# A change to a kernel

A Trainium2 kernel in raw Bass. Each change is traced through the code before it is run; then its result is given, and at the end why.

## The inputs

From the reference program:

~~~python
kernel_name = 'mk_perceiver_d4_seqx_r4_dc8f76'
~~~

The reference program's inputs, by name, type and shape:

~~~text
x: float32 [32, 64, 256]
ctx_1024: float32 [32, 256, 256]
mask_Bx1x1xS2_fk0: float32 [32, 1, 1, 256]
L0_xattn_Wq: float32 [256, 256]
L0_xattn_bq: float32 [256]
L0_xattn_Wk: float32 [256, 256]
L0_xattn_bk: float32 [256]
L0_xattn_Wv: float32 [256, 256]
L0_xattn_bv: float32 [256]
L0_xattn_Wo: float32 [256, 256]
L0_xattn_bo: float32 [256]
L0_attn_gamma: float32 [256]
L0_attn_beta: float32 [256]
L0_attn_Wqkv: float32 [256, 768]
L0_attn_Wout: float32 [256, 256]
L0_ffn_gW1: float32 [256, 256]
L0_ffn_gb1: float32 [256]
L0_ffn_gW2: float32 [8, 256]
L0_ffn_gb2: float32 [8]
L0_ffn_eW1: float32 [8, 1024, 256]
L0_ffn_eb1: float32 [8, 1024]
L0_ffn_eW2: float32 [8, 256, 1024]
L0_ffn_eb2: float32 [8, 256]
L1_xattn_ln_l_w: float32 [256]
L1_xattn_ln_l_b: float32 [256]
L1_xattn_ln_c_w: float32 [256]
L1_xattn_ln_c_b: float32 [256]
L1_xattn_Wq: float32 [256, 1024]
L1_xattn_Wkv: float32 [256, 2048]
L1_xattn_Wo: float32 [1024, 256]
L1_xattn_bo: float32 [256]
L1_attn_wq: float32 [256, 256]
L1_attn_wk: float32 [256, 256]
L1_attn_wv: float32 [256, 256]
L1_attn_wo: float32 [256, 256]
L1_attn_gn_w: float32 [256]
L1_attn_gn_b: float32 [256]
L1_ffn_Wg: float32 [256, 8]
L1_ffn_W_in: float32 [8, 256, 1024]
L1_ffn_W_out: float32 [8, 512, 256]
L2_attn_Wqkv: float32 [768, 256]
L2_attn_bqkv: float32 [768]
L2_attn_Wo: float32 [256, 256]
L2_attn_bo: float32 [256]
L2_attn_wq: float32 [16]
L2_attn_wk: float32 [16]
L2_ffn_tile_sigs: float32 [8, 32]
L2_ffn_W: float32 [8, 256, 256]
L2_ffn_b: float32 [8, 256]
L3_xattn_Wq: float32 [256, 256]
L3_xattn_bq: float32 [256]
L3_xattn_Wk: float32 [256, 256]
L3_xattn_bk: float32 [256]
L3_xattn_Wv: float32 [256, 256]
L3_xattn_bv: float32 [256]
L3_xattn_Wo: float32 [256, 256]
L3_xattn_bo: float32 [256]
L3_attn_W_zf: float32 [256, 128]
L3_attn_b_zf: float32 [128]
L3_attn_W_hf: float32 [256, 128]
L3_attn_b_hf: float32 [128]
L3_attn_W_zs: float32 [256, 128]
L3_attn_b_zs: float32 [128]
L3_attn_W_hs: float32 [256, 128]
L3_attn_b_hs: float32 [128]
L3_attn_W_g: float32 [256, 256]
L3_attn_b_g: float32 [256]
L3_ffn_w_gate: int32 [768, 256]
L3_ffn_w_up: int32 [768, 256]
L3_ffn_w_down: int32 [256, 768]
~~~

## The kernel

This version passes the check below. Parts that the changes do not touch are left out, as marked.

~~~python
import math
from contextlib import ExitStack, contextmanager
import concourse.bass as bass
from concourse import mybir
ALU = mybir.AluOpType
ACT = mybir.ActivationFunctionType
F32 = mybir.dt.float32
I32 = mybir.dt.int32
R32 = mybir.dt.float32r
AX_X = mybir.AxisListType.X
P = 128
BATCH = 32
SEQ = 64
DIM = 256
KC = DIM // P
TOKENS = BATCH * SEQ
# ... lines 17 to 19 left out
EPS = 1e-5
# ... lines 21 to 46 left out
class Chain:
    def __init__(self, eng, sem, base=0):
        self.eng, self.sem, self.base, self.n = eng, sem, base, 0
    def __call__(self, ins):
        self.n += 1
        ins.then_inc(self.sem, 1)
        self.eng.wait_ge(self.sem, self.base + self.n)
# ... lines 54 to 88 left out
class CrossWeights:
# ... lines 90 to 136 left out
    def prepare(self, pool):
        for u in range(2):
            pool.memset(self.V[u][:, :, :, :, :], 0.0 if self.OWN else 1.0).then_inc(self.s_set, 1)
        if self.OWN:
# ... lines 141 to 143 left out
            pool.tensor_tensor(self.WL[:, :, :], self.W[:, :, :], self.WH[:, :, :].bitcast(F32), ALU.subtract).then_inc(self.s_wl, 1)
            for b in range(2):
                pool.wait_ge(self.s_ct[b], 16)
                pool.tensor_copy(self.CH[b][:, :, :], self.CT[b][:, :, :]).then_inc(self.s_ch, 1)
                pool.wait_ge(self.s_ch, b + 1)
                pool.tensor_tensor(self.CL[b][:, :, :], self.CT[b][:, :, :], self.CH[b][:, :, :].bitcast(F32),
                                   ALU.subtract).then_inc(self.s_cl, 1)
            pool.wait_ge(self.s_w, 96)
            pool.tensor_copy(self.BVS[:, :, :], self.BV[:, :].unsqueeze(2).broadcast_to([P, KC, P])).then_inc(self.s_const, 1)
        else:
            pool.wait_ge(self.s_set, 2)
            for b in range(2):
                self.values(pool, b)
class ClippedWeights:
    GB = 4
    GT = 2 * GB
    INNER = HEADS * 64
    PIECES = [(c, q) for c in range(KC) for q in range(2)]
    def __init__(self, sb, sem, ctx, ln_w, ln_b, wkv, wo, bo):
        self.ln_w, self.ln_b, self.wkv, self.wo, self.bo = ln_w, ln_b, wkv, wo, bo
        self.groups = ctx.rearrange("(g b) (t p) d -> g p (b t) d", b=self.GB, p=P)
        self.WH, self.WL = sb("cc_wkv_high", [P, KC, 2 * self.INNER], R32), sb("cc_wkv_low", [P, KC, 2 * self.INNER], R32)
        self.RAW = [sb("cc_wkv_raw", [P, self.INNER]) for _ in range(2)]
        self.FIRST = sb("cc_first_rows", [P, self.GT, DIM])
        self.COL = sb("cc_columns", [P, 2, KC])
        self.stats = sb("cc_stats", [P, self.GT, 6])
        self.diff, self.mean, self.var = sb("cc_diff", [P, self.GT]), sb("cc_mean", [P, self.GT]), sb("cc_var", [P, self.GT])
        self.std = sb("cc_std", [P, self.GT])
        self.rstd = [sb("cc_rstd", [P, self.GT]) for _ in range(2)]
        self.shift = [sb("cc_shift", [P, self.GT]) for _ in range(2)]
        self.s_raw = [sem(f"raw_weights{u}_loaded") for u in range(2)]
        self.s_col, self.s_wh, self.s_wl = sem("columns_loaded"), sem("w_high_ready"), sem("w_low_ready")
        self.s_in = [sem(f"rows{u}_loaded") for u in range(2)]
        self.s_stat, self.s_d, self.s_var, self.s_std, self.s_sc = (sem("statistics_ready"), sem("dve_step"), sem("variances_ready"),
                                                                    sem("roots_ready"), sem("scales_ready"))
        self.s_norm = sem("rows_normed")
        self.ROWS = None
    def rows_of(self, g):
        return self.FIRST[:, :, :] if g == 0 else self.ROWS[:, g % 2, :, :]
    def load(self, sp):
        sp.dma_start(self.rows_of(0), self.groups[0]).then_inc(self.s_in[0], 16)
        sp.dma_start(self.COL[:, 0, :], self.ln_w).then_inc(self.s_col, 16)
        sp.dma_start(self.COL[:, 1, :], self.ln_b).then_inc(self.s_col, 16)
    def load_more(self, sp):
        for n, (c, q) in enumerate(self.PIECES):
            if n >= 2:
                sp.wait_ge(self.s_wl, n - 1)
            sp.dma_start(self.RAW[n % 2][:, :], self.wkv[c * P:(c + 1) * P, q * self.INNER:(q + 1) * self.INNER]).then_inc(self.s_raw[n % 2], 16)
    def prepare(self, pool):
        for n, (c, q) in enumerate(self.PIECES):
            cols = slice(q * self.INNER, (q + 1) * self.INNER)
            pool.wait_ge(self.s_raw[n % 2], 16 * (n // 2 + 1))
            pool.tensor_copy(self.WH[:, c, cols], self.RAW[n % 2][:, :]).then_inc(self.s_wh, 1)
            pool.wait_ge(self.s_wh, n + 1)
            pool.tensor_tensor(self.WL[:, c, cols], self.RAW[n % 2][:, :], self.WH[:, c, cols].bitcast(F32), ALU.subtract).then_inc(self.s_wl, 1)
        for b in range(self.GB):
            self.normalise(pool, b)
    def statistics(self, dve, g):
        stats, mean, diff, var = self.stats, self.mean, self.diff, self.var
        link = Chain(dve, self.s_d, g * 9)
        dve.wait_ge(self.s_in[g % 2], 16 * (g // 2 + 1))
        for t in range(self.GT):
            dve.bn_stats(stats[:, t, :], self.rows_of(g)[:, t, :]).then_inc(self.s_stat, 1)
        dve.wait_ge(self.s_stat, g * self.GT + self.GT)
        link(dve.tensor_tensor(mean[:, :], stats[:, :, 1], stats[:, :, 4], ALU.add))
        link(dve.tensor_scalar(mean[:, :], mean[:, :], 0.5, None, ALU.mult))
        link(dve.tensor_tensor(diff[:, :], stats[:, :, 1], stats[:, :, 4], ALU.subtract))
        link(dve.tensor_tensor(diff[:, :], diff[:, :], diff[:, :], ALU.mult))
        link(dve.tensor_scalar(diff[:, :], diff[:, :], DIM / 4.0, None, ALU.mult))
# ... lines 213 to 218 stand in the diff
    def scales(self, dve, g):
        rstd, shift = self.rstd[g % 2], self.shift[g % 2]
        link = Chain(dve, self.s_d, g * 9 + 7)
        dve.wait_ge(self.s_std, g + 1)
        if g >= 2:
            dve.wait_ge(self.s_norm, (g - 1) * self.GB)
        link(dve.reciprocal(rstd[:, :], self.std[:, :]))
        link(dve.tensor_tensor(shift[:, :], self.mean[:, :], rstd[:, :], ALU.mult))
        dve.tensor_scalar(shift[:, :], shift[:, :], -1.0, None, ALU.mult).then_inc(self.s_sc, 1)
    def normalise(self, pool, b):
        g, t = b // self.GB, (b % self.GB) * 2
        pool.wait_ge(self.s_sc, g + 1)
        for k in range(2):
            r = self.rows_of(g)[:, t + k, :]
            last = pool.tensor_scalar(r, r, self.rstd[g % 2][:, t + k:t + k + 1], self.shift[g % 2][:, t + k:t + k + 1], ALU.mult, ALU.add)
        last.then_inc(self.s_norm, 1)
class LinearWeights:
    def __init__(self, sb, sem, d):
        self.d = d
        self.W, self.WO = sb("la_wqkv", [P, KC, 3 * DIM]), sb("la_wout", [P, KC, DIM])
        self.SH = sb("la_same_head_and_heads", [P, P + 8])
        self.s_w = sem("weights_loaded")
    def load(self, sp):
        d = self.d
        sp.dma_start(self.W[:, :, :], rows_to_sbuf(d["L0_attn_Wqkv"])).then_inc(self.s_w, 16)
        sp.dma_start(self.WO[:, :, :], rows_to_sbuf(d["L0_attn_Wout"])).then_inc(self.s_w, 16)
        sp.dma_start(self.SH[:, 0:P], d["same_head"]).then_inc(self.s_w, 16)
        sp.dma_start(self.SH[:, P:P + 8], d["heads8"]).then_inc(self.s_w, 16)
class GateWeights:
    def __init__(self, sb, sem, d):
        self.d = d
        self.W1, self.B1 = sb("mg_w1", [P, KC, DIM]), sb("mg_b1", [P, KC])
        self.W2S, self.B2S = sb("mg_w2", [P, KC, 8]), sb("mg_b2", [1, 8])
        self.s_w = sem("weights_loaded")
    def load(self, sp):
        d = self.d
        sp.dma_start(self.W1[:, :, :], rows_to_sbuf(d["L0_ffn_gW1T"])).then_inc(self.s_w, 16)
        sp.dma_start(self.B1[:, :], d["L0_ffn_gb1_col"]).then_inc(self.s_w, 16)
        sp.dma_start(self.W2S[:, :, :], rows_to_sbuf(d["L0_ffn_gW2T"])).then_inc(self.s_w, 16)
        sp.dma_start(self.B2S[:, :], row(d["L0_ffn_gb2"])).then_inc(self.s_w, 16)
class PositionWeights:
    E, DFF = 8, 1024
    def __init__(self, sb, sem, d):
        self.d = d
        self.W1N, self.W2N = sb("mx_w1_by_input", [P, KC, self.E, P]), sb("mx_w2_by_hidden", [P, self.E, DIM])
        self.W1R, self.W2R = sb("mx_w1_expert_last", [P, KC, P, self.E]), sb("mx_w2_expert_last", [P, DIM, self.E])
        self.EB1, self.EB2 = sb("mx_b1", [P, self.DFF]), sb("mx_b2", [P, DIM])
        self.s_w1, self.s_w2, self.s_b = sem("w1_loaded"), sem("w2_loaded"), sem("biases_loaded")
        self.s_r1, self.s_r2 = sem("w1_reordered"), sem("w2_reordered")
    def load1(self, sp, ob):
        for c in range(KC):
            sp.dma_start(self.W1N[:, c, :, :], self.d["L0_ffn_eW1T"][:, c * P:(c + 1) * P, ob * P:(ob + 1) * P].rearrange(
                "e p o -> p e o")).then_inc(self.s_w1, 16)
    def load2(self, sp, ob):
        sp.dma_start(self.W2N[:, :, :], self.d["L0_ffn_eW2T"][:, ob * P:(ob + 1) * P, :].rearrange("e p d -> p e d")).then_inc(self.s_w2, 16)
    def load(self, sp):
        self.load1(sp, 0)
        self.load2(sp, 0)
        for r in range(4):
            sp.dma_start(self.EB1[32 * r:32 * r + self.E, :], self.d["L0_ffn_eb1"]).then_inc(self.s_b, 16)
            sp.dma_start(self.EB2[32 * r:32 * r + self.E, :], self.d["L0_ffn_eb2"]).then_inc(self.s_b, 16)
    def reorder1(self, pool, ob):
        pool.wait_ge(self.s_w1, 16 * KC * (ob + 1))
        for c in range(KC):
            last = pool.tensor_copy(self.W1R[:, c, :, :], self.W1N[:, c, :, :].rearrange("p e o -> p o e"))
        last.then_inc(self.s_r1, 1)
    def reorder2(self, pool, ob):
        pool.wait_ge(self.s_w2, 16 * (ob + 1))
        pool.tensor_copy(self.W2R[:, :, :], self.W2N[:, :, :].rearrange("p e d -> p d e")).then_inc(self.s_r2, 1)
# ... lines 288 to 310 left out
class HeadWeights:
# ... lines 312 to 322 left out
    def prepare(self, pool, c):
# ... lines 324 to 326 left out
        pool.tensor_tensor(self.WL[:, c, :], self.W[:, c, :], self.WH[:, c, :].bitcast(F32), ALU.subtract).then_inc(self.s_wl, 1)
# ... lines 328 to 420 left out
class GroupNorm:
# ... lines 422 to 424 left out
    def __init__(self, sb, sem, X, XNT, ident, ST, twice=False, affine=None, residual=False):
        self.X, self.XNT, self.ident, self.ST = X, XNT, ident, ST
        self.affine, self.residual, self.roots = affine, residual, 2 if twice else 1
        n = self.roots
# ... lines 429 to 442 left out
    def statistics(self, dve, i):
        dve.bn_stats(self.ST[:, i, :], self.X[:, i, :]).then_inc(self.s_st, 1)
        dve.wait_ge(self.s_st, i + 1)
        dve.bn_aggr(self.MV[:, i, :], self.ST[:, i, :]).then_inc(self.s_mv, 1)
    def guess(self, dve, g):
        n, t = self.roots, slice(g * self.GROUP, (g + 1) * self.GROUP)
        half, bits, root = self.half[:, t, :], self.bits[:, t, :], self.root[:, t, :]
        link = Chain(dve, self.s_dve, g * (n + 1))
        dve.wait_ge(self.s_mv, (g + 1) * self.GROUP)
        link(dve.tensor_scalar(half[:, :, 0], self.MV[:, t, 1], 0.5, 0.5 * EPS, ALU.mult, ALU.add))
        if n == 2:
            link(dve.tensor_scalar(half[:, :, 1], self.MV[:, t, 1], 0.5 * (1.0 + EPS), 0.5 * EPS * EPS, ALU.mult, ALU.add))
        link(dve.tensor_scalar(bits, half.bitcast(I32), 1, None, ALU.logical_shift_right))
        dve.tensor_scalar(root.bitcast(I32), bits, -1.0, float(self.MAGIC), ALU.mult, ALU.add).then_inc(self.s_guess, 1)
    def refine(self, eng, g):
        t = slice(g * self.GROUP, (g + 1) * self.GROUP)
        half, root, step, mean = self.half[:, t, :], self.root[:, t, :], self.step[:, t, :], self.MV[:, t, 0]
        shift, gain, back = self.shift[:, t], self.gain[:, t], self.back[:, t]
        link = Chain(eng, self.s_newton, g * (4 * self.STEPS + 1 + self.residual))
# ... lines 462 to 467 left out
        if self.residual:
            eng.tensor_scalar(gain, root[:, :, 0], 1.0, 1.0, ALU.mult, ALU.add)
            link(eng.tensor_tensor(back, mean, root[:, :, 0], ALU.mult))
            eng.tensor_scalar(back, back, -1.0, 0.0, ALU.mult, ALU.add)
        link(eng.tensor_tensor(shift, mean, root[:, :, self.roots - 1], ALU.mult))
        eng.tensor_scalar(shift, shift, -1.0, 0.0, ALU.mult, ALU.add).then_inc(self.s_scale, 1)
    def normalise(self, pool, u):
# ... lines 475 to 477 left out
        for k in range(2):
            i = 2 * u + k
            last = pool.tensor_scalar(self.XN[:, i % 4, :], self.X[:, i, :], self.root[:, i, self.roots - 1:self.roots], self.shift[:, i:i + 1],
# ... lines 481 to 506 left out
def layernorm_transposed(nc, X, XNT, ident, ST, twice=False, affine=None, residual=False, rows=None, by_position=False, fresh=False,
                         loads=(), prepare=None, logits=None):
    NU = TILES // 2
    with stage(nc) as (sb, ps, sem):
        XN = sb("ln_xn", [P, TILES, DIM]) if rows is None else rows
        diff, squared = sb("ln_diff", [P, TILES]), sb("ln_diff_squared", [P, TILES])
        twice_mean, mean, total = sb("ln_mean_sum", [P, TILES]), sb("ln_mean", [P, TILES]), sb("ln_square_sum", [P, TILES])
# ... lines 514 to 519 left out
        s_col, s_eps, s_st, s_d, s_var, s_std = (sem("ln_columns_loaded"), sem("ln_eps_set"), sem("ln_statistics_ready"), sem("ln_dve_step"),
# ... lines 521 to 524 left out
        with nc.Block() as block:
# ... lines 526 to 533 left out
            def _(pool):
                nc.gpsimd.memset(eps[:, :], EPS).then_inc(s_eps, 1)
# ... lines 536 to 538 left out
            def _(dve):
                link = Chain(dve, s_d)
                if fresh:
                    for t in range(TILES):
                        nc.vector.bn_stats(ST[:, t, :], X[:, t, :]).then_inc(s_st, 1)
                    dve.wait_ge(s_st, TILES)
                nc.vector.tensor_tensor(total[:, :], ST[:, :, 2], ST[:, :, 5], ALU.add)
                link(nc.vector.tensor_tensor(diff[:, :], ST[:, :, 1], ST[:, :, 4], ALU.subtract))
                link(nc.vector.scalar_tensor_tensor(squared[:, :], diff[:, :], DIM / 4.0, diff[:, :], ALU.mult, ALU.mult))
                nc.vector.tensor_tensor(total[:, :], total[:, :], squared[:, :], ALU.add).then_inc(s_var, 1)
                link(nc.vector.tensor_tensor(twice_mean[:, :], ST[:, :, 1], ST[:, :, 4], ALU.add))
                link(nc.vector.tensor_scalar(mean[:, :], twice_mean[:, :], 0.5, None, ALU.mult))
                dve.wait_ge(s_std, 1)
                if twice:
                    link(nc.vector.reciprocal(rstd[:, :], std[:, :]))
                    link(nc.vector.tensor_tensor(left[:, :], rstd[:, :], rstd[:, :], ALU.mult))
                    dve.wait_ge(s_var, 1)
                    nc.vector.tensor_tensor(left[:, :], left[:, :], total[:, :], ALU.mult).then_inc(s_var, 1)
# ... lines 557 to 562 left out
                for t in range(TILES):
                    nc.vector.tensor_scalar(XN[:, t, :], X[:, t, :], mean[:, t:t + 1], by[:, t:t + 1], ALU.subtract,
                                            ALU.mult).then_inc(s_norm, 1)
                if residual:
                    link(nc.vector.tensor_scalar(gain[:, :], rstd[:, :], 1.0, None, ALU.add))
                    link(nc.vector.scalar_tensor_tensor(shift[:, :], mean[:, :], -1.0, rstd[:, :], ALU.mult, ALU.mult))
# ... lines 569 to 583 left out
                    if logits and u >= 2:
                        pe.wait_ge(s_out, u - 1)
                        logits(pe, XNT, u - 2)
                if logits:
                    for u in range(NU - 2, NU):
                        pe.wait_ge(s_out, u + 1)
                        logits(pe, XNT, u)
            @block.scalar
            def _(act):
                act.wait_ge(s_eps, 1)
                nc.scalar.activation(std[:, 0:1], eps[:, 0:1], ACT.Sqrt).then_inc(s_warm, 1)
                act.wait_ge(s_warm, 1)
                act.wait_ge(s_var, 1)
                nc.scalar.activation(std[:, :], total[:, :], ACT.Sqrt, bias=eps[:, 0:1], scale=1.0 / DIM).then_inc(s_std, 1)
                if logits:
                    nc.scalar.activation(std2[:, 0:1], eps[:, 0:1], ACT.Exp)
                if twice:
                    act.wait_ge(s_var, 2)
                    nc.scalar.activation(std2[:, :], left[:, :], ACT.Sqrt, bias=eps[:, 0:1], scale=1.0 / DIM).then_inc(s_std, 1)
                if affine:
                    act.wait_ge(s_col, 32)
                for u in range(NU):
                    act.wait_ge(s_flip, u + 1)
                    cols = slice(2 * u * P, (2 * u + 2) * P)
                    got = flip[u % 4][:, :, :, :]
                    if affine:
                        for c in range(KC):
                            last = nc.scalar.activation(XNT[:, c, cols], got[:, c].rearrange("p k n -> p (k n)"), ACT.Identity,
                                                        bias=col[:, 1, c:c + 1], scale=col[:, 0, c:c + 1])
                    elif by_position:
                        last = nc.scalar.copy(XNT[:, :, :].rearrange("p c (s b) -> p c b s", b=BATCH)[:, :, 4 * u:4 * u + 4, :],
                                              got.rearrange("p c k (b s) -> p c (k b) s", b=2))
                    else:
                        last = nc.scalar.copy(XNT[:, :, cols], got.rearrange("p c k n -> p c (k n)"))
                    last.then_inc(s_out, 1)
def project_transposed(nc, XNT, dst, held, chunks, aside=None):
    TC = 512
    NT = TOKENS // TC
    with stage(nc) as (sb, ps, sem):
        W, B, s_w, s_b = held.W, held.B, held.s_w, held.s_b
        bias = held.bias
        WS = [sb("pj_w_part", [P, KC, chunks * P], R32) for _ in range(2)]
        XS = [sb("pj_x_part", [P, KC, 2, TC], R32) for _ in range(2)]
        out = [ps("pj_out", [P, TC]) for _ in range(4)]
        s_mm, s_st = sem("pj_multiplied"), sem("pj_stored")
        s_wh, s_wl, s_xh, s_xl = (sem("pj_w_high_ready"), sem("pj_w_low_ready"), sem("pj_x_high_ready"), sem("pj_x_low_ready"))
        jobs = [(t, m) for t in range(NT) for m in range(chunks)]
        with nc.Block() as block:
            if aside is not None and isinstance(aside, ClippedWeights):
                @block.sync
                def _(sp):
                    aside.load_more(sp)
            if aside is not None:
                @block.gpsimd
                def _(pool):
                    aside.prepare(pool)
            @block.scalar
            def _(act):
                def high_weights(m):
                    cols = slice(m * P, (m + 1) * P)
                    nc.scalar.copy(WS[0][:, :, cols], W[:, :, cols]).then_inc(s_wh, 1)
                def high_input(t):
                    if t >= 2:
                        act.wait_ge(s_mm, (t - 1) * chunks)
                    for c in range(KC):
                        nc.scalar.copy(XS[0][:, c, t % 2, :], XNT[:, c, t * TC:(t + 1) * TC]).then_inc(s_xh, 1)
                act.wait_ge(s_w, 16)
                high_weights(0)
                high_input(0)
# ... lines 653 to 661 stand in the diff
                keep_busy(nc, out[3][:, 0:P], XNT[:, 0, 0:P], 7)
                for n, (t, m) in enumerate(jobs):
                    if t == 0:
                        pe.wait_ge(s_wl, m + 1)
                    if n >= 4:
                        pe.wait_ge(s_st, n - 3)
                    for c in range(KC):
                        if m == 0:
                            pe.wait_ge(s_xl, KC * t + c + 1)
                        last = three_passes(nc, out[n % 4][:, :], [v[:, c, m * P:(m + 1) * P] for v in WS],
                                            [v[:, c, t % 2, :] for v in XS], c == 0, c == KC - 1)
                    last.then_inc(s_mm, 1)
            @block.vector
            def _(dve):
                def low_weights(m):
                    cols = slice(m * P, (m + 1) * P)
                    dve.wait_ge(s_wh, m + 1)
                    nc.vector.tensor_tensor(WS[1][:, :, cols], W[:, :, cols], WS[0][:, :, cols].bitcast(F32), ALU.subtract).then_inc(s_wl, 1)
                def low_input(t):
                    for c in range(KC):
                        dve.wait_ge(s_xh, KC * t + c + 1)
                        nc.vector.tensor_tensor(XS[1][:, c, t % 2, :], XNT[:, c, t * TC:(t + 1) * TC],
                                                XS[0][:, c, t % 2, :].bitcast(F32), ALU.subtract).then_inc(s_xl, 1)
                low_weights(0)
                low_input(0)
                for m in range(1, chunks):
                    low_weights(m)
                low_input(1)
                if bias is not None:
                    dve.wait_ge(s_b, 16)
                for n, (t, m) in enumerate(jobs):
                    dve.wait_ge(s_mm, n + 1)
                    cols = slice(t * TC, (t + 1) * TC)
                    if bias is not None:
                        last = nc.vector.tensor_scalar(dst[:, m, cols], out[n % 4][:, :], B[:, m:m + 1], None, ALU.add)
# ... lines 697 to 705 stand in the diff
def cross_attention(nc, X, ST, QT, ident, ones, held, norm, mask=None, loads=(), ahead=None):
    OWN = held.OWN
    NB = BATCH
    WAYS = 4 if OWN else 2
    GR, NR = KC, 4
    FILLS = []
    if OWN:
        FILLS += [("K", 0), ("V", 0), ("K", 1)]
    for b in range(NB):
        if OWN and b + 2 < NB:
            FILLS.append(("K", b + 2))
        if OWN and b + 1 < NB:
            FILLS.append(("V", b + 1))
    PLACE = {f: n for n, f in enumerate(FILLS)}
    with stage(nc) as (sb, ps, sem):
        NCT = held.NCT
        CT, V, S16, HALF = held.CT, held.V, held.S16, held.HALF
        KT = [sb("ca_kT", [P, KC, NKEY]) for _ in range(2)] if OWN else None
        QB = [sb("ca_q_spread", [P, GR, 2, SEQ]) for _ in range(2)]
        PR = [sb("ca_probs", [P, 8, NKEY]) for _ in range(2)]
        PT = [sb("ca_probsT", [P, 8, 2, P]) for _ in range(2)]
        nmax = [sb("ca_neg_max", [P, 8]) for _ in range(2)]
        sums = [sb("ca_sums", [P, 8]) for _ in range(2)]
        rinv = [sb("ca_inv_sums", [P, 8]) for _ in range(2)]
        RB = [sb("ca_inv_spread", [P, GR, NR, 2, 16]) for _ in range(2)]
        RT = sb("ca_inv_sumsT", [P, GR, SEQ])
        AT = [sb("ca_attendedT", [P, GR, P]) for _ in range(2)]
        PAR = sb("ca_head_parity", [P, 2])
        if OWN:
            WH, WL, CH, CL, WO, BO, BK, BVS = held.WH, held.WL, held.CH, held.CL, held.WO, held.BO, held.BK, held.BVS
            s_wl, s_ch, s_cl = held.s_wl, held.s_ch, held.s_cl
            BB = sb("ca_bias_rows", [P, DIM])
        else:
            s_cn, s_vr = held.s_cn, held.s_vr
        if mask is not None:
            MK = [sb("ca_mask", [P, NKEY]) for _ in range(2)]
            MB, MH = sb("ca_mask_scaled", [P, NKEY]), sb("ca_mask_high", [P, NKEY], R32)
            ML = sb("ca_mask_high_low_rows", [P, NKEY])
            MR = [sb("ca_mask_rows", [P, NKEY], R32) for _ in range(2)]
            ONE, LOW = sb("ca_ones", [P, P], R32), sb("ca_low_row", [P, 1])
        psS = ps("ca_scores", [P, NR, 512])
        psT = [ps("ca_probs_flipped", [P, 4, P]) for _ in range(2 if OWN else 3)]
        psA = ps("ca_shared", [P, 512]) if OWN else None
        psO = ps("ca_out", [P, 512])
        psA2 = psA[:, :].rearrange("p (a b) -> p a b", a=2) if OWN else None
        psW = psO[:, P:P + DIM]
        NORM = {b: 2 * (b // 8 - 1) + (b % 8 == 5) for b in range(8, NB) if b % 8 in (3, 5)}
        TURN = {b + 2: u for b, u in NORM.items()}
        s_w, s_set, s_const, s_ct = held.s_w, held.s_set, held.s_const, held.s_ct
        s_bias, s_bb, s_xb = sem("bias_rows_summed"), sem("bias_rows_ready"), sem("x_biased")
        s_mk = [sem(f"mask{u}_loaded") for u in range(2)]
        s_mb, s_ml, s_mr, s_one = sem("mask_scaled"), sem("mask_high_selected"), sem("mask_rows_ready"), sem("mask_constants_ready")
        s_fill, s_empty = sem("shared_filled"), sem("shared_emptied")
        s_wf, s_we = sem("output_ready"), sem("x_updated")
        s_q, s_s, s_mx, s_e = sem("queries_spread"), sem("scores_ready"), sem("max_ready"), sem("probs_ready")
        s_t, s_ta, s_td = sem("probs_flipped"), sem("probsT_by_act"), sem("probsT_by_dve")
        s_rb, s_ri, s_rt, s_o, s_at = sem("inv_sums_spread"), sem("inv_sums_ready"), sem("inv_sumsT_ready"), sem("attended"), sem("attendedT_ready")
        NW = 16 * (6 if OWN else 2)
        with nc.Block() as block:
            @block.sync
            def _(sp):
                def load(b):
                    if b >= NCT:
                        if OWN:
                            sp.wait_ge(s_cl, b - NCT + 1)
                        else:
                            sp.wait_ge(s_s, (b - NCT + 1) * 2)
                        held.load_context(sp, b)
                    if not OWN and b >= 2:
                        sp.wait_ge(s_vr, b - 1)
# ... lines 776 to 1014 left out
            def _(dve):
# ... lines 1016 to 1027 left out
                def low(b):
                    dve.wait_ge(s_ch, b + 1)
                    nc.vector.tensor_tensor(CL[b % NCT][:, :, :], CT[b % NCT][:, :, :], CH[b % NCT][:, :, :].bitcast(F32),
                                            ALU.subtract).then_inc(s_cl, 1)
# ... lines 1032 to 1046 left out
                def statistics(i):
                    dve.wait_ge(s_we, i + 1)
                    norm.statistics(dve, i)
                    if i % 4 == 3:
                        norm.guess(dve, i // 4)
# ... lines 1052 to 1066 left out
                for b in range(NB):
# ... lines 1068 to 1083 left out
                    if b and b % 2 == 0:
                        statistics(b // 2 - 1)
                finish(TILES - 1)
                statistics(TILES - 1)
def plain_cross_attention(nc, X, QT, ident, held, norm, loads, ahead):
# ... lines 1089 to 1102 left out
    with stage(nc) as (sb, ps, sem):
# ... lines 1104 to 1123 left out
        with nc.Block() as block:
# ... lines 1125 to 1170 left out
            def _(pe):
                def claim(f):
                    if PLACE[f] >= 3:
# ... lines 1174 to 1176 left out
                        elif kind == "U":
# ... lines 1178 to 1271 left out
            def _(dve):
# ... lines 1273 to 1289 left out
                def statistics(i):
                    dve.wait_ge(s_x, i + 1)
                    norm.statistics(dve, i)
                    if i % 4 == 3:
                        norm.guess(dve, i // 4)
# ... lines 1295 to 1298 left out
                for b in range(NB):
# ... lines 1300 to 1307 left out
                    if b and b % 2 == 0:
                        statistics(b // 2 - 1)
                divide(TILES - 1)
                statistics(TILES - 1)
def clipped_cross_attention(nc, X, ST, XNT, QT, ident, ones, held, clip):
    NB, M, D = BATCH, 8, 64
    INNER = HEADS * D
    GB = 4
    NG = NB // GB
    GT = 2 * GB
# ... lines 1318 to 1328 left out
    ROWS = XNT[:, :, :].rearrange("p c n -> p (c n)").rearrange("p (u t d) -> p u t d", u=2, t=GT)
    held.ROWS = ROWS
    with stage(nc) as (sb, ps, sem):
# ... lines 1332 to 1353 left out
        s_in, s_norm, s_ch, s_cl = held.s_in, held.s_norm, sem("ctx_high_ready"), sem("ctx_low_ready")
# ... lines 1355 to 1363 left out
        with nc.Block() as block:
            @block.sync
            def _(sp):
                def rows(g):
                    if g >= 3:
                        sp.wait_ge(s_cf, g * GB - GB)
                    sp.dma_start(held.rows_of(g), held.groups[g]).then_inc(s_in[g % 2], 16)
# ... lines 1371 to 1378 left out
            def _(pool):
# ... lines 1380 to 1382 left out
                for b in range(NB):
# ... lines 1384 to 1391 left out
                    if b == 1:
                        pool.wait_ge(s_wo, 16)
                        for q in range(4):
# ... lines 1395 to 1397 left out
                            nc.gpsimd.tensor_tensor(WOL[:, m, :], held.FIRST[:, m, :], WOH[:, m, :].bitcast(F32), ALU.subtract).then_inc(s_ol, 1)
            @block.tensor
            def _(pe):
# ... lines 1401 to 1404 left out
                def flip(b):
# ... lines 1406 to 1410 left out
                    for c in range(KC):
                        for k in range(2):
                            last = nc.tensor.transpose(dst[:, c * NKEY + k * P:c * NKEY + (k + 1) * P],
                                                       held.rows_of(b // GB)[:, t + k, c * P:(c + 1) * P], ident[:, :])
# ... lines 1415 to 1434 left out
                def scores(b, k):
# ... lines 1436 to 1441 left out
                    elif b >= 2:
# ... lines 1443 to 1507 left out
            def _(act):
# ... lines 1509 to 1539 left out
                for b in range(NB):
# ... lines 1541 to 1551 left out
                    if b % GB == 0 and b // GB + 1 < NG:
                        held.roots(act, b // GB + 1)
                turned_high(NB - 1)
            @block.vector
            def _(dve):
                def low(b):
                    dve.wait_ge(s_ch, b + 1)
                    nc.vector.tensor_tensor(CL[b % 2][:, :, :], CT[:, :, :], CH[b % 2][:, :, :].bitcast(F32), ALU.subtract).then_inc(s_cl, 1)
# ... lines 1560 to 1576 left out
                def turned(b):
                    dve.wait_ge(s_th, b + 1)
                    half = slice((b % 2) * SEQ, (b % 2 + 1) * SEQ)
                    nc.vector.tensor_tensor(ATL[:, :, half].rearrange("p (g j) q -> p j g q", g=2),
                                            psT.rearrange("p (j g q) -> p j g q", j=4, g=2),
                                            ATH[:, :, half].bitcast(F32).rearrange("p (g j) q -> p j g q", g=2), ALU.subtract).then_inc(s_tl, 1)
# ... lines 1583 to 1585 left out
                def row_statistics(i):
                    dve.wait_ge(s_we, i + 1)
                    nc.vector.bn_stats(ST[:, i, :], X[:, i, :])
# ... lines 1589 to 1592 left out
                for b in range(NB):
# ... lines 1594 to 1601 left out
                    if b % GB == 0 and b // GB + 1 < NG:
                        held.statistics(dve, b // GB + 1)
# ... lines 1604 to 1616 left out
def linear_attention(nc, X, ST, XNT, ident, held, norm):
    LAST = TILES - 1
    def is_first(i):
        return isinstance(i, int) and i == 0
    with stage(nc) as (sb, ps, sem):
# ... lines 1622 to 1641 left out
        s_m, s_kv, s_o, s_d, s_a = sem("kv_summed"), sem("kv_ready"), sem("out_ready"), sem("dve_step"), sem("attended_ready")
        s_at, s_atc, s_y, s_x = sem("attended_flipped"), sem("attendedT_ready"), sem("out_projected"), sem("x_updated")
        with nc.Block() as block:
# ... lines 1645 to 1760 left out
            def _(dve):
# ... lines 1762 to 1780 left out
                def divide(i):
                    link = Chain(dve, s_d, i * 2)
# ... lines 1783 to 1793 left out
                def statistics(i):
                    dve.wait_ge(s_x, i + 1)
                    nc.vector.bn_stats(ST[:, i, :], X[:, i, :])
                def body(i):
# ... lines 1798 to 1804 left out
                    if not is_first(i):
                        statistics(i - 1)
# ... lines 1807 to 1817 left out
                statistics(LAST - 1)
                update(LAST)
                statistics(LAST)
def mixed_experts(nc, X, XNT, ident, ones, held, held_by_position):
    E, DFF, TC = 8, 1024, 512
    NT = TOKENS // TC
    with ExitStack() as outer:
        def keep(name, shape):
            return outer.enter_context(nc.sbuf_tensor(name, shape, F32))
        GB = keep("me_gate_blocks", [P, 2, SEQ // 2, 4])
        GR = keep("me_gate_rows", [P, SEQ, BATCH])
        with stage(nc) as (sb, ps, sem):
# ... lines 1830 to 1840 left out
            jobs = [(m, t) for m in range(KC) for t in range(NT)]
# ... lines 1842 to 2189 left out
def route_tokens(nc, XN, ones, held):
# ... lines 2191 to 2197 left out
    with stage(nc) as (sb, ps, sem):
# ... lines 2199 to 2220 left out
        s_mx, s_e, s_d, s_ohc, s_cn = sem("logits_shifted"), sem("exp_ready"), sem("dve_step"), sem("choices_ready"), sem("counts_ready")
        s_z, s_x, s_q, s_io, s_ct = sem("zeros_set"), sem("rows_stored"), sem("results_zeroed"), sem("counting_summed"), sem("counting_ready")
        s_eq, s_b, s_a, s_in, s_tok = sem("slot_tiles_matched"), sem("second_values_ready"), sem("lanes_matched"), sem("slots_summed"), sem("slots_ready")
        ZR = 8 * P
        GROUP = 8
        with nc.Block() as block:
# ... lines 2227 to 2246 left out
            def _(pe):
# ... lines 2248 to 2259 left out
                last.then_inc(s_in, 1)
# ... lines 2261 to 2274 left out
            def _(dve):
                link = Chain(dve, s_d)
# ... lines 2277 to 2279 left out
                nc.vector.tensor_tensor(L[:, :, :], PL, m[:, :].unsqueeze(2).broadcast_to(S), ALU.subtract).then_inc(s_mx, 1)
                nc.vector.tensor_scalar(LANE[:, :], SPARE[:, 0:1], -float(E * CAP) + 1.0, None, ALU.add)
                nc.vector.tensor_scalar(NUM[:, :], SPARE[:, :], SPARE[:, 0:1], 1.0 / P, ALU.subtract, ALU.mult)
# ... lines 2283 to 2291 left out
                nc.vector.tensor_tensor(WOS[0][1][:, :, :], WO[:, :, :], WOS[0][0][:, :, :].bitcast(F32), ALU.subtract).then_inc(s_ol, 1)
# ... lines 2293 to 2303 left out
                link(nc.vector.tensor_tensor(dst[:, :, :], src[:, :, :], TOT[:, :, :], ALU.subtract))
# ... lines 2305 to 2331 left out
                for c in range(KC):
                    dve.wait_ge(s_ih, c + 1)
                    nc.vector.tensor_tensor(WIS[0][1][:, c, :], WI[:, c, :], WIS[0][0][:, c, :].bitcast(F32), ALU.subtract).then_inc(s_il, 1)
                dve.wait_ge(s_in, 1)
# ... lines 2336 to 2338 left out
                link(nc.vector.scalar_tensor_tensor(token[:, :], number[:, :], -1.0, second[:, :], ALU.add, ALU.subtract))
# ... lines 2340 to 2351 left out
def routed_experts(nc, X, ST, XNT, XN, ident, held):
# ... lines 2353 to 2361 left out
    with stage(nc) as (sb, ps, sem):
# ... lines 2363 to 2394 left out
        with nc.Block() as block:
# ... lines 2396 to 2500 left out
            def _(dve):
                def low_hidden(e, k):
# ... lines 2503 to 2505 left out
                    nc.vector.tensor_tensor(HT[e % 2][1][:, f, cols], HF[k % 2][:, :], HT[e % 2][0][:, f, cols].bitcast(F32),
                                            ALU.subtract).then_inc(s_h, 1)
                def low_in(e, c):
                    dve.wait_ge(s_ih, e * KC + c + 1)
                    nc.vector.tensor_tensor(WIS[e % 2][1][:, c, :], WI[:, c, :], WIS[e % 2][0][:, c, :].bitcast(F32), ALU.subtract).then_inc(s_il, 1)
                def low_out(e):
                    dve.wait_ge(s_oh, e + 1)
                    nc.vector.tensor_tensor(WOS[e % 2][1][:, :, :], WO[:, :, :], WOS[e % 2][0][:, :, :].bitcast(F32), ALU.subtract).then_inc(s_ol, 1)
# ... lines 2514 to 2537 left out
                def low_rows(e, j):
# ... lines 2539 to 2541 left out
                    nc.vector.tensor_tensor(XT[e % 2][1][:, :, cols], psF[n % 2][:, :, :],
                                            XT[e % 2][0][:, :, cols].bitcast(F32), ALU.subtract).then_inc(s_xt, 1)
                in_order(hidden, exchange)
                for g in range(GROUPS):
# ... lines 2546 to 2554 left out
                    for w in range(TG):
                        t = g * TG + w
                        dve.wait_ge(s_x, 2 * g * TG + TG + w + 1)
                        nc.vector.bn_stats(ST[:, t, :], X[:, t, :])
# ... lines 2559 to 2585 left out
def normed_heads(nc, X, XNT, QKT, VA, ident, held, norm):
    NX, NR, NS, LAG = 7, 6, 3, 4
    with stage(nc) as (sb, ps, sem):
# ... lines 2589 to 2603 left out
        with nc.Block() as block:
            @block.gpsimd
            def _(pool):
                def low(t):
                    pool.wait_ge(s_xh, t + 1)
                    nc.gpsimd.tensor_tensor(XL[t % NX][:, :, :], XNT[:, :, t * P:(t + 1) * P], XH[t % NX][:, :, :].bitcast(F32),
                                            ALU.subtract).then_inc(s_xl, 1)
# ... lines 2611 to 2716 left out
def softmax_attention(nc, X, ST, QKT, VA, ident, held):
    NR = 4
    with stage(nc) as (sb, ps, sem):
# ... lines 2720 to 2739 left out
        with nc.Block() as block:
# ... lines 2741 to 2852 left out
            def _(dve):
                def take(i):
# ... lines 2855 to 2858 left out
                    for n in range(2):
                        if i:
                            dve.wait_ge(s_e, 2 * i + n - 1)
                        nc.vector.tensor_tensor(SC[:, 8 * n:8 * n + 8, :].rearrange("p (r a) k -> p r a k", r=2), four[:, 2 * n:2 * n + 2],
                                                most[:, 8 * n:8 * n + 8].rearrange("p (r a) -> p r a", r=2).unsqueeze(3)
                                                .broadcast_to([P, 2, 4, SEQ]), ALU.subtract).then_inc(s_mv, 1)
# ... lines 2865 to 2875 left out
                def statistics(i):
                    dve.wait_ge(s_x, i + 1)
                    nc.vector.bn_stats(ST[:, i, :], X[:, i, :])
# ... lines 2879 to 2881 left out
                for i in range(TILES + 2):
# ... lines 2883 to 2886 left out
                    if i >= 2:
                        statistics(i - 2)
                    if 1 <= i <= TILES:
                        update(i - 1)
def retention_attention(nc, X, ST, QKT, VA, held):
    NR = 4
    with stage(nc) as (sb, ps, sem):
# ... lines 2894 to 2898 left out
        mean = sb("rn_means", [P, 2, KC])
# ... lines 2900 to 2902 left out
        var, std = sb("rn_vars", [P, 2, KC]), sb("rn_stds", [P, 2, KC])
# ... lines 2904 to 2915 left out
        with nc.Block() as block:
# ... lines 2917 to 2989 left out
            def _(act):
# ... lines 2991 to 2995 left out
                def roots(i):
                    act.wait_ge(s_va, i + 1)
                    nc.scalar.activation(std[:, :, :], var[:, :, :], ACT.Sqrt).then_inc(s_rt, 1)
# ... lines 2999 to 3008 left out
                for i in range(TILES):
                    if i:
                        roots(i - 1)
# ... lines 3012 to 3014 left out
                roots(TILES - 1)
                result(TILES - 1)
            @block.vector
            def _(dve):
# ... lines 3019 to 3031 left out
                def center(i):
                    dve.wait_ge(s_gm, i + 1)
                    nc.vector.tensor_copy(mean[:, :, :].rearrange("p b g -> p (b g)"), psM[:, 0:4]).then_inc(s_mc, 1)
# ... lines 3035 to 3037 left out
                    nc.vector.tensor_tensor(C[i % 2][:, :, :, :], O, mean[:, :, :].unsqueeze(3).broadcast_to([P, 2, KC, SEQ]),
                                            ALU.subtract).then_inc(s_c, 1)
# ... lines 3040 to 3044 left out
                def variance(i):
# ... lines 3046 to 3048 left out
                    nc.vector.tensor_scalar(var[:, :, :].rearrange("p b g -> p (b g)"), psM[:, 0:4], EPS, None, ALU.add).then_inc(s_va, 1)
# ... lines 3050 to 3060 left out
                def statistics(i):
                    dve.wait_ge(s_x, i + 1)
                    nc.vector.bn_stats(ST[:, i, :], X[:, i, :])
# ... lines 3064 to 3067 left out
                for i in range(TILES):
# ... lines 3069 to 3079 left out
                    if i >= 2:
                        statistics(i - 2)
# ... lines 3082 to 3085 left out
                statistics(TILES - 2)
                statistics(TILES - 1)
def choose_tiles(nc, X, ident, ones, WHICH, BT, d):
    E = 8
    with stage(nc) as (sb, ps, sem):
# ... lines 3091 to 3102 left out
        s_in, s_one, s_w, s_sn, s_sc, s_d, s_oh, s_t, s_oht, s_b = (
            sem("x_loaded"), sem("ones_set"), sem("small_loaded"), sem("signs_ready"), sem("scores_ready"), sem("dve_step"),
            sem("onehot_ready"), sem("onehot_flipped"), sem("onehotT_ready"), sem("biases_picked"))
        with nc.Block() as block:
            @block.sync
            def _(sp):
# ... lines 3109 to 3113 left out
                sp.dma_start(X[:, :, :], d["x"].rearrange("(t b) s d -> (b s) t d", b=2)).then_inc(s_in, 16)
                sp.wait_ge(s_in, 16)
# ... lines 3116 to 3132 left out
            def _(dve):
                link = Chain(dve, s_d)
# ... lines 3135 to 3137 left out
                nc.vector.tensor_tensor(SN[:, :], SN[:, :], lt[:, :], ALU.subtract).then_inc(s_sn, 1)
# ... lines 3139 to 3254 left out
def gated_recurrence(nc, X, ST, XNT, ident, held, aside, norm):
    TC = 512
    NT = TOKENS // TC
    with stage(nc) as (sb, ps, sem):
# ... lines 3259 to 3271 left out
        with nc.Block() as block:
            @block.gpsimd
            def _(pool):
                aside.prepare(pool)
# ... lines 3276 to 3278 left out
            def _(pe):
# ... lines 3280 to 3309 left out
                for t in range(NT):
                    if t + 1 < NT:
# ... lines 3312 to 3314 left out
                    if t + 1 < NT:
# ... lines 3316 to 3322 left out
                flip(NT - 1)
            @block.scalar
            def _(act):
# ... lines 3326 to 3338 left out
                for t in range(NT):
                    for m in range(2):
                        if t + 1 < NT:
# ... lines 3342 to 3348 left out
            def _(dve):
# ... lines 3350 to 3372 left out
                def statistics(t):
                    for j in range(2):
                        dve.wait_ge(s_x, 2 * t + j + 1)
                        for k in range(2):
                            n = 4 * t + 2 * j + k
                            nc.vector.bn_stats(ST[:, n, :], X[:, n, :])
# ... lines 3379 to 3382 left out
                for t in range(NT):
                    if t + 1 < NT:
# ... lines 3385 to 3387 left out
                    if t + 1 < NT:
                        recur(t + 1, 1)
                    if t:
                        statistics(t - 1)
                    for m in range(2):
                        gated(t, m)
                update(NT - 1)
                statistics(NT - 1)
def swiglu_quantised(nc, X, XNT, held):
    HID, TC = 768, 512
    NF = HID // P
    NT = TOKENS // TC
    TPC = TC // P
    ORDER = [("up", 0), ("up", 1), ("down", 0), ("up", 2), ("down", 1), ("up", 3), ("down", 2), ("down", 3)]
    with stage(nc) as (sb, ps, sem):
# ... lines 3403 to 3416 left out
        with nc.Block() as block:
# ... lines 3418 to 3452 left out
            def _(act):
# ... lines 3454 to 3475 left out
                for what, n in ORDER:
                    if what == "down":
                        continue
                    for f in range(NF):
# ... lines 3480 to 3485 left out
                        if f == 2 and n + 1 < NT:
# ... lines 3487 to 3489 left out
            def _(dve):
                def low_input(t):
                    for c in range(KC):
                        dve.wait_ge(s_xh, KC * t + c + 1)
                        nc.vector.tensor_tensor(XS[1][:, c, t % 2, :], XNT[:, c, t * TC:(t + 1) * TC],
                                                XS[0][:, c, t % 2, :].bitcast(F32), ALU.subtract).then_inc(s_xl, 1)
                def low(k):
                    n, f = k // NF, k % NF
                    dve.wait_ge(s_hh, k + 1)
                    nc.vector.tensor_tensor(HT[n % 2][1][:, f, :], HF[k % 2][:, :], HT[n % 2][0][:, f, :].bitcast(F32),
                                            ALU.subtract).then_inc(s_h, 1)
# ... lines 3501 to 3506 left out
                for f in range(NF):
                    cols = slice(f * P, (f + 1) * P)
                    for u in range(2):
                        dve.wait_ge(s_wh, 2 * f + u + 1)
                        nc.vector.tensor_tensor(WS[u][1][:, :, cols], W[u][:, :, cols], WS[u][0][:, :, cols].bitcast(F32),
                                                ALU.subtract).then_inc(s_wl, 1)
                for what, n in ORDER:
                    if what == "up":
                        for f in range(NF):
# ... lines 3516 to 3519 left out
                            if k == 0:
                                dve.wait_ge(s_dh, 1)
                                nc.vector.tensor_tensor(WDS[1][:, :, :], WD[:, :, :], WDS[0][:, :, :].bitcast(F32),
                                                        ALU.subtract).then_inc(s_dl, 1)
                            if f == 2 and n + 1 < NT:
# ... lines 3525 to 3532 left out
def perceiver(nc, d, out):
# ... lines 3534 to 3537 left out
    with ExitStack() as ctx:
# ... lines 3539 to 3549 left out
        with held(nc, kept) as (sb, sem):
            a = LinearWeights(sb, sem, d)
            norm = GroupNorm(sb, sem, X, XNT, ident, ST, twice=True, residual=True, affine=(d["L0_attn_gamma_col"], d["L0_attn_beta_col"]))
            with held(nc, kept) as (sb, sem):
# ... lines 3554 to 3557 left out
                with nc.sbuf_tensor("l0x_qT", [P, KC, TOKENS], F32) as QT:
                    project_transposed(nc, XNT, QT, q, KC, aside=w)
# ... lines 3560 to 3566 left out
        if "L1x" in STAGES:
            with held(nc, kept) as (sb, sem):
                w = ClippedWeights(sb, sem, d["ctx"], d["L1_xattn_ln_c_w_col"], d["L1_xattn_ln_c_b_col"], d["L1_xattn_Wkv"],
                                   d["L1_xattn_Wo"], d["L1_xattn_bo"])
                with nc.sbuf_tensor("l1x_qT", [P, 8, TOKENS], F32) as QT:
                    with held(nc, kept) as (sb, sem):
# ... lines 3573 to 3575 left out
                        project_transposed(nc, XNT, QT, q, 8, aside=w)
# ... lines 3577 to 3609 left out
        with held(nc, kept) as (sb, sem):
            f = QuantisedWeights(sb, sem, d)
            with held(nc, kept) as (sb, sem):
                a = RecurrenceWeights(sb, sem, d)
                norm = GroupNorm(sb, sem, X, XNT, ident, ST)
                with held(nc, kept) as (sb, sem):
# ... lines 3616 to 3619 left out
                    with nc.sbuf_tensor("l3x_qT", [P, KC, TOKENS], F32) as QT:
                        project_transposed(nc, XNT, QT, q, KC, aside=w)
# ... lines 3622 to 3706 left out
~~~

## The check

Each version is built for the chip and then run in the instruction-level simulator with its race detector on. The run must end, and the outputs must be finite and agree with the reference within bounds. A version can fail by a data race, a semaphore race, a deadlock, NaN or inf, wrong values, a read of memory that it has not written, or a refusal by the build. The simulator fills memory that was never written with NaN and refuses most reads of bytes that still belong to an earlier tile.

## Change 1, to the kernel above

~~~diff
--- before.py
+++ after.py
@@ -213,6 +213,30 @@
         link(dve.tensor_tensor(var[:, :], stats[:, :, 2], stats[:, :, 5], ALU.add))
         link(dve.tensor_tensor(var[:, :], var[:, :], diff[:, :], ALU.add))
         dve.tensor_scalar(var[:, :], var[:, :], 1.0 / DIM, EPS, ALU.mult, ALU.add).then_inc(self.s_var, 1)
+    def first_statistics(self, dve, k):
+        stats, mean, diff, var = self.stats, self.mean, self.diff, self.var
+        link = Chain(dve, self.s_d, k - self.GT)
+        if k == 0:
+            dve.wait_ge(self.s_in[0], 16)
+        if k < self.GT:
+            dve.bn_stats(stats[:, k, :], self.rows_of(0)[:, k, :]).then_inc(self.s_stat, 1)
+        elif k == self.GT:
+            dve.wait_ge(self.s_stat, self.GT)
+            link(dve.tensor_tensor(mean[:, :], stats[:, :, 1], stats[:, :, 4], ALU.add))
+        elif k == self.GT + 1:
+            link(dve.tensor_scalar(mean[:, :], mean[:, :], 0.5, None, ALU.mult))
+        elif k == self.GT + 2:
+            link(dve.tensor_tensor(diff[:, :], stats[:, :, 1], stats[:, :, 4], ALU.subtract))
+        elif k == self.GT + 3:
+            link(dve.tensor_tensor(diff[:, :], diff[:, :], diff[:, :], ALU.mult))
+        elif k == self.GT + 4:
+            link(dve.tensor_scalar(diff[:, :], diff[:, :], DIM / 4.0, None, ALU.mult))
+        elif k == self.GT + 5:
+            link(dve.tensor_tensor(var[:, :], stats[:, :, 2], stats[:, :, 5], ALU.add))
+        elif k == self.GT + 6:
+            link(dve.tensor_tensor(var[:, :], var[:, :], diff[:, :], ALU.add))
+        elif k == self.GT + 7:
+            dve.tensor_scalar(var[:, :], var[:, :], 1.0 / DIM, EPS, ALU.mult, ALU.add).then_inc(self.s_var, 1)
     def roots(self, act, g):
         act.wait_ge(self.s_var, g + 1)
         act.activation(self.std[:, :], self.var[:, :], ACT.Sqrt).then_inc(self.s_std, 1)
@@ -653,9 +677,9 @@
                 for m in range(1, chunks):
                     high_weights(m)
                 high_input(1)
-                if isinstance(aside, ClippedWeights):
-                    aside.roots(act, 0)
                 for t in range(2, NT):
+                    if isinstance(aside, ClippedWeights) and t == NT - 1:
+                        aside.roots(act, 0)
                     high_input(t)
             @block.tensor
             def _(pe):
@@ -697,9 +721,12 @@
                     else:
                         last = nc.vector.tensor_copy(dst[:, m, cols], out[n % 4][:, :])
                     last.then_inc(s_st, 1)
-                    if isinstance(aside, ClippedWeights) and n == 4:
-                        aside.statistics(dve, 0)
-                    if isinstance(aside, ClippedWeights) and n == 6:
+                    if isinstance(aside, ClippedWeights) and 2 <= n < 6:
+                        for k in (2 * n - 4, 2 * n - 3):
+                            aside.first_statistics(dve, k)
+                    if isinstance(aside, ClippedWeights) and 6 <= n < 14:
+                        aside.first_statistics(dve, n + 2)
+                    if isinstance(aside, ClippedWeights) and n == 18:
                         aside.scales(dve, 0)
                     if m == chunks - 1 and t + 2 < NT:
                         low_input(t + 2)
~~~

### Trace

1. The diff, hunk by hunk.
 - Hunk 1 adds `first_statistics(self, dve, k)`, which works on `stats`, `mean`, `diff`, `var`, `FIRST`, and on `s_in[0]`, `s_stat`, `s_d`, `s_var`.
 - Hunk 2, on ScalarE in `project_transposed`, moves `aside.roots(act, 0)` from before the `t` loop to just before `high_input(3)`. It reads `var`, writes `std`, waits on `s_var` and increments `s_std`.
 - Hunk 3, on VectorE, replaces `statistics(dve, 0)` at n == 4 by sixteen small steps at n = 2 to 13, and moves `scales(dve, 0)` from n == 6 to n == 18.

2. Which step runs when? `for k in (2 * n - 4, 2 * n - 3)` gives k = 0,1 at n = 2; 2,3 at n = 3; 4,5 at n = 4; 6,7 at n = 5. `first_statistics(dve, n + 2)` gives k = 8 at n = 6, k = 12 at n = 10, and k = 15 at n = 13. With GB = 4, GT = 8, so k runs over 0..15 once each, in order. All branches from `k < self.GT` to `GT + 7` are met, with none repeated.

3. Does n reach 18? The clipped call is `project_transposed(nc, XNT, QT, q, 8, aside=w)`. TOKENS = 2048 and TC = 512, so NT = 4 and there are 32 jobs. n = 18 is t = 2, m = 2. The calls with KC chunks have 8 jobs; the two calls marked with `KC` stand beside other context classes, and `isinstance` keeps them out.

4. Chain counts. A new `Chain` is made on every call, so does its count restart wrongly? The base is `k - self.GT`. At k = 8 the base is 0, the link increments `s_d` to 1 and waits for 1. At k = 9 the base is 1 and the wait is for 2. At k = 14 the base is 6 and the wait is for 7. For k < 8 the base is negative, but no link is called; k = 15 also has no link. `scales` uses base `0 * 9 + 7`, so it waits for 8 and 9. The later `statistics(dve, 1)` has base 9 and first waits for 10. The totals are the same as with the removed `statistics(dve, 0)`: seven plus two. Each wait follows its own increment on the only engine that increments `s_d`, so no other increment can meet it.

5. The input wait. The old call waited `s_in[g % 2]` for 16 before all eight `bn_stats`; now only k == 0 waits. VectorE's queue is strict FIFO and its waits stand in the same stream, so k = 1..7 are issued after that wait has passed. The producer is `sp.dma_start(self.rows_of(0), self.groups[0]).then_inc(self.s_in[0], 16)`. The full 16 is awaited, which the Trainium skill's DMA page requires for data to have landed. The caller of `load` stands in lines left out; the wait value is unchanged, and nothing shown makes that load depend on VectorE progress between n = 2 and n = 4.

6. Are `stats` read too early, now that they are spread over four jobs? k = 0..7 each increment `s_stat` by 1, giving 8 in total. k == 8 runs `dve.wait_ge(self.s_stat, self.GT)` before reading `stats[:, :, 1]`. All eight columns have finished. Group 1 waits for `1 * 8 + 8 = 16`, consistent with 8 already given. All later readers of `stats`, k = 10 and 13, follow that wait.

7. Read-after-write among the links. The Trainium skill's VectorE page warns that the drain does not make a same-engine read safe, so each pair needs a wait.
 - k = 9 reads `mean` from k = 8, and `s_d` 1 was awaited.
 - k = 11 reads `diff` from k = 10 after 3; k = 12 reads it after 4.
 - k = 14 reads `var` after 6 and `diff` after 5.
 - k = 15 reads `var` after 7, then increments `s_var`.
 The projection instructions between them touch `dst`, `out`, `XS[1]`, and not these buffers. The arithmetic matches the old method operand for operand: mean sum times 0.5, squared difference times DIM / 4, then 1 / DIM and EPS.

8. `roots` and the ScalarE order. ScalarE now runs `high_input(2)`, `roots(0)`, `high_input(3)`. Can the `s_var` wait close a cycle? `s_var` comes at n = 13 on VectorE. Getting there needs job 13 multiplied, which is t = 1 and uses `s_xl` up to 4 from `low_input(1)`, issued before the jobs loop. At n = 7 VectorE runs `low_input(2)`, waiting `s_xh` for 5 and 6. Those come from `high_input(2)`, which waits `s_mm >= 8`, met by job 7, and stands before `roots`. So n = 13 is reached without `roots`.

9. The next turn: at n = 15 `low_input(3)` waits `s_xh` for 7 and 8. That needs `high_input(3)`, preceded by `roots(0)`, whose `s_var` increment was issued at n = 13, and needs `s_mm >= 16`. Job 15 needs `s_st >= 12`, given when VectorE stores job 11. VectorE sits past its n = 15 copy, so all of these are met. PE job 16 needs `s_xl >= 5`, given at n = 7, and `s_st >= 13`. Job 24 needs `s_xl >= 7`, given at n = 15. No cycle remains.

10. `scales(dve, 0)` at n = 18 waits `s_std >= 1`. `roots(0)` is before `high_input(3)`, whose halves VectorE already consumed at n = 15. The wait is met; it also orders the read of `std`. `mean` was settled at k = 9. `rstd` is linked at 8, `shift` at 9, and the negation increments `s_sc`.

11. Pool. `normalise(pool, b)` waits `s_sc >= 1`, then overwrites `FIRST` in place. Could it overwrite rows still read by `bn_stats`? `s_sc` follows n = 18, after the `s_stat` wait at n = 6, so the reads are finished. Its later start blocks nobody in this block: the SP waits in `load_more` use `s_wl`, incremented in Pool's weight loop before any `normalise`. VectorE, ScalarE and PE wait on nothing that Pool increments there.

12. Write-after-read into the next stage. `statistics(dve, 1)` overwrites `var`, last read by `roots(0)`. `s_std >= 1` was awaited in `scales(dve, 0)` on the same queue, so that read has ended. The next write of `std`, by `roots(act, 1)`, waits `s_var >= 2`, which comes after `scales(dve, 0)` with its awaited reciprocal.

13. Legality. The instructions and operand shapes are those of `statistics`, all in SBUF. No allocation is added, so space does not change. A Sqrt between two copies asks for a table set, but the ScalarE page says copy is in every set.

14. Weighing. No fault was found. The riskiest new access is the read of all `stats` columns at k = 8, closed by `dve.wait_ge(self.s_stat, self.GT)`; the riskiest new wait is `roots(0)` in front of `high_input(3)`, closed by k = 15 falling at n = 13, before `low_input(3)` at n = 15. The forecast is a pass.

Verdict before the run: it passes the check (chance of passing: 96 in 100).

### Result

The version passed the check.

## Why change 1 passed

A near version deadlocked:

~~~text
DeadlockException: Deadlock detected!
simulate(): machine quiescent with 55 timeline(s) still parked — deadlock:
  core 0 I-12287: parked on SemWait { wait: SyncWait { sync_type: semaphore, id: 167, ant_name: Some("h_scales_ready_1"), wait_mode: sem_ge_imm, wait_value: Some(1), wait_reg: None }, receive_overhead_ns: 35 }
  core 0 I-12317: parked on SemWait { wait: SyncWait { sync_type: semaphore, id: 165, ant_name: Some("h_variances_ready_1"), wait_mode: sem_ge_imm, wait_value: Some(1), wait_reg: None }, receive_overhead_ns: 8 }
[cut]
~~~

From that version to this one:

~~~diff
--- before.py
+++ after.py
@@ -722,7 +722,10 @@
                         last = nc.vector.tensor_copy(dst[:, m, cols], out[n % 4][:, :])
                     last.then_inc(s_st, 1)
-                    if isinstance(aside, ClippedWeights) and n >= 2:
-                        aside.first_statistics(dve, n - 2)
-                    if isinstance(aside, ClippedWeights) and n == 20:
+                    if isinstance(aside, ClippedWeights) and 2 <= n < 6:
+                        for k in (2 * n - 4, 2 * n - 3):
+                            aside.first_statistics(dve, k)
+                    if isinstance(aside, ClippedWeights) and 6 <= n < 14:
+                        aside.first_statistics(dve, n + 2)
+                    if isinstance(aside, ClippedWeights) and n == 18:
                         aside.scales(dve, 0)
                     if m == chunks - 1 and t + 2 < NT:
~~~

The risky place is a loop of waits between VectorE and ScalarE. ScalarE runs `aside.roots(act, 0)` before `high_input(3)`, and `roots` waits `s_var` for 1. VectorE runs `low_input(3)` at n = 15, where `m == chunks - 1 and t + 2 < NT` holds with t = 1; it waits `s_xh` for 7 and 8, which only `high_input(3)` gives. So the `s_var` increment, k = 15, must be issued on VectorE no later than n = 15 and before that `low_input`.

The line that keeps this is `6 <= n < 14` with `aside.first_statistics(dve, n + 2)`: k = 15 falls at n = 13.

The near version ran `aside.first_statistics(dve, n - 2)`, which puts k = 15 at n = 17. VectorE stops at n = 15 inside `low_input(3)`, after only k = 13, while ScalarE stands in `roots(0)`. The wait printed as `h_variances_ready_1` for 1 is likely that `roots` wait, and `h_scales_ready_1` for 1 is likely Pool's `normalise`, blocked downstream because `scales` at n == 20 is never reached.

Each engine runs its stream in order; in the near version each engine's next wait needs an increment that stands later in the other's stream.

The trace in hindsight. The forecast was right. Steps 8 and 9 decided it: they place `s_var` at n = 13, `low_input(3)` at n = 15, and show that nothing VectorE needs up to n = 13 depends on `roots`. Those are the positions that separate this version from the deadlocked one. Step 3 rests partly on left-out lines for the class of `w` in the KC calls, and step 5 for the caller of `load`. The passing run settles the doubts about deadlock and about the `s_d` counts as far as the simulator goes; a chip was not run.

To carry over. When work on one in-order engine is spread over loop trips and its consumer on another engine is moved in front of something the first engine needs, find the trip of the last increment and the trip of that need, and check that the increment is issued first.
